# A change to a kernel

A Trainium2 kernel in raw Bass. Each change is traced through the code before it is run; then its result is given, and at the end why.

## The inputs

From the reference program:

~~~python
kernel_name = 'mk_seq_postln_d4_jaxref_r8_fc1d3a'
~~~

The reference program's inputs, by name, type and shape:

~~~text
L0_attn_x: float32 [4, 512, 128]
L0_attn_w_qkv: float32 [128, 384]
L0_attn_ln_w: float32 [128]
L0_attn_w_proj: float32 [128, 128]
L0_ffn_router_weight: float32 [16, 128]
L0_ffn_e_bias: float32 [16]
L0_ffn_gate_w: float32 [16, 64, 128]
L0_ffn_up_w: float32 [16, 64, 128]
L0_ffn_down_w: float32 [16, 128, 64]
L0_ffn_sh_gate_w: float32 [128, 128]
L0_ffn_sh_up_w: float32 [128, 128]
L0_ffn_sh_down_w: float32 [128, 128]
L1_attn_Wq: float32 [24, 128]
L1_attn_Wk: float32 [24, 128]
L1_attn_Wv: float32 [128, 128]
L1_attn_Wo: float32 [128, 128]
L1_attn_scale: float32 []
L1_ffn_w_g: float32 [128, 8]
L1_ffn_c_fc: float32 [8, 128, 512]
L1_ffn_c_proj: float32 [8, 512, 128]
L2_attn_w_aq: float32 [128, 8, 128]
L2_attn_w_ak: float32 [128, 8, 128]
L2_attn_w_av: float32 [128, 8, 128]
L2_attn_w_ao: float32 [8, 128, 128]
L2_ffn_positions: int32 [128]
L2_ffn_theta: float32 [32]
L2_ffn_gamma1: float32 [128]
L2_ffn_gamma2: float32 [128]
L2_ffn_q_w: float32 [128, 1024]
L2_ffn_q_b: float32 [1024]
L2_ffn_k_w: float32 [128, 1024]
L2_ffn_k_b: float32 [1024]
L2_ffn_v_w: float32 [128, 1024]
L2_ffn_v_b: float32 [1024]
L2_ffn_o_w: float32 [1024, 128]
L2_ffn_o_b: float32 [128]
L2_ffn_router_w: float32 [128, 31]
L2_ffn_router_b: float32 [31]
L2_ffn_sh_w1: float32 [128, 128]
L2_ffn_sh_b1: float32 [128]
L2_ffn_sh_w2: float32 [128, 128]
L2_ffn_sh_b2: float32 [128]
L2_ffn_re_w1: float32 [31, 128, 128]
L2_ffn_re_b1: float32 [31, 128]
L2_ffn_re_w2: float32 [31, 128, 128]
L2_ffn_re_b2: float32 [31, 128]
L3_attn_W_in: float32 [512, 128]
L3_attn_conv_w: float32 [256, 1, 4]
L3_attn_conv_b: float32 [256]
L3_attn_W_gates: float32 [512, 256]
L3_attn_b_gates: float32 [512]
L3_attn_forget_base: float32 [256]
L3_attn_W_out: float32 [128, 256]
L3_attn_gamma1: float32 [128]
L3_attn_gamma2: float32 [128]
L3_attn_W_grow: float32 [512, 128]
L3_attn_W_shrink: float32 [128, 256]
L3_ffn_task_ids: int32 [4]
L3_ffn_gw1: float32 [128, 256]
L3_ffn_gb1: float32 [256]
L3_ffn_gw2: float32 [256, 8]
L3_ffn_gb2: float32 [8]
L3_ffn_We1: float32 [8, 128, 256]
L3_ffn_be1: float32 [8, 256]
L3_ffn_We2: float32 [8, 256, 128]
L3_ffn_be2: float32 [8, 128]
L3_ffn_Ws1: float32 [128, 256]
L3_ffn_bs1: float32 [256]
L3_ffn_Ws2: float32 [256, 128]
L3_ffn_bs2: float32 [128]
~~~

## The kernel

This version passes the check below. Parts that the changes do not touch are left out, as marked.

~~~python
from contextlib import ExitStack
import numpy as np
import concourse.bass as bass
from concourse import mybir
F32 = mybir.dt.float32
BF16 = mybir.dt.bfloat16
U32 = mybir.dt.uint32
F32R = mybir.dt.float32r
ACT = mybir.ActivationFunctionType
ALU = mybir.AluOpType
AX = mybir.AxisListType
P = 128
B = 4
T = 512
N = B * T
NT = N // P
# ... lines 17 to 25 left out
class Stage:
    def __init__(self, core, name):
        self.core, self.nc, self.name = core, core.nc, name
# ... lines 29 to 38 left out
    def sem(self, name):
        self.sems.append(self.nc.alloc_semaphore(f"{self.name}_{name}"))
        return self.sems[-1]
class Steps:
    def __init__(self, engine, sem, base=0):
        self.engine, self.sem, self.base, self.n = engine, sem, base, 0
    def __call__(self, instruction):
        self.n += 1
        instruction.then_inc(self.sem, 1)
        self.engine.wait_ge(self.sem, self.base + self.n)
class Ahead:
# ... lines 50 to 53 left out
    def tensor(self, pe, out_ready):
# ... lines 55 to 59 left out
class Core:
    def __init__(self, nc, ctx, dram):
# ... lines 62 to 67 left out
        self.psum = ctx.enter_context(nc.psum_tensor("psum", [P, 8, T], F32))
        self.ident = sb("ident", [P, P])
        self.mean_w = sb("mean_w", [P, P])
# ... lines 71 to 74 left out
        self.maskb = sb("maskb", [P, P], BF16)
        self.rope_tables = sb("rope_tables", [P, 4, T])
def recycle(core):
# ... lines 78 to 83 stand in the diff
    c1 = 6.28125
    c2 = float(np.float32(np.round((two_pi - c1) * 2 ** 22) / 2 ** 22))
    c3 = float(two_pi - c1 - c2)
    magic = 1.5 * 2 ** 23
    tables, scale = core.rope_tables, 64 ** -0.5
    sin = tables[:, 3, :]
    with Stage(core, "load") as st:
# ... lines 91 to 94 left out
        x_loaded = [st.sem(f"x{b}_loaded") for b in range(B)]
        ident_loaded, angles_loaded, consts_loaded, tiles_ready, reduced, sin_ready, dve_step = (st.sem(n) for n in (
            "ident_loaded", "angles_loaded", "consts_loaded", "tiles_ready", "reduced", "sin_ready", "dve_step"))
        with nc.Block() as block:
            @block.sync
            def _(sp):
# ... lines 101 to 109 left out
                for to, name in ((core.mean_w, "c_mean_w"), (core.center_w, "c_center_w"), (core.eps, "c_eps")):
# ... lines 111 to 150 left out
class Norm:
    def __init__(self, core, st, name, src, dst, *, center, eps_col, gamma=None, src_ready=None, xc=(4, 5, 6, 7), var=(2, 3)):
        self.core, self.nc, self.src, self.dst, self.center, self.eps_col, self.gamma, self.src_ready = core, core.nc, src, dst, center, eps_col, gamma, src_ready
        self.sq, self.rs = (st.sb(f"{name}_{n}", [P, 2, T]) for n in ("sq", "rs"))
        self.centered, self.squared, self.var_ready, self.ln_ready, self.rs_ready, self.out_ready = (
            st.sem(f"{name}_{n}") for n in ("centered", "squared", "var_ready", "ln_ready", "rs_ready", "out_ready"))
# ... lines 157 to 159 left out
    def wait(self, engine, b):
        engine.wait_ge(self.out_ready, b + 1)
    def x_in(self, b):
        return self.xc[b] if self.center else self.src[:, cols(b)]
# ... lines 164 to 167 left out
    def square(self, engine, nc_engine, b):
        if self.center:
# ... lines 170 to 174 left out
        to = self.sq[:, b % 2, :]
        if self.center:
# ... lines 177 to 179 left out
    def variance(self, pe, b):
# ... lines 181 to 183 left out
        self.nc.tensor.matmul(self.var[b], self.core.mean_w[:], self.sq[:, b % 2, :], start=True, stop=True).then_inc(self.var_ready, 1)
    def inverse(self, act, b):
        act.wait_ge(self.var_ready, b + 1)
        if b >= 2:
            act.wait_ge(self.out_ready, b - 1)
# ... lines 189 to 191 left out
    def scale(self, dve, b):
        dve.wait_ge(self.rs_ready, b + 1)
        if self.gamma is None:
            self.nc.vector.tensor_tensor(self.dst[:, cols(b)], self.x_in(b), self.rs[:, b % 2, :], ALU.mult).then_inc(self.out_ready, 1)
        else:
            self.nc.vector.scalar_tensor_tensor(self.dst[:, cols(b)], self.x_in(b), self.gamma, self.rs[:, b % 2, :], ALU.mult, ALU.mult).then_inc(self.out_ready, 1)
class Head:
    def __init__(self, core, first, second=None, ahead=None):
        self.core, self.first, self.second, self.ahead = core, first, second, ahead or Ahead()
        self.last = second or first
# ... lines 202 to 204 left out
    def gpsimd(self, pool):
        if self.second is not None:
            for b in range(B):
# ... lines 208 to 213 stand in the diff
            if 1 <= b <= B:
                first.variance(pe, b - 1)
# ... lines 216 to 221 left out
        self.ahead.tensor(pe, self.last.out_ready)
    def scalar(self, act):
        self.core.nc.scalar.preload_act_table_set("natural_log_exp_and_others")
        first = self.first
        if first.center:
            first.square(act, None, 0)
        for b in range(B):
            if first.center and b + 1 < B:
# ... lines 230 to 237 left out
    def vector(self, dve):
        first, second, nc = self.first, self.second, self.core.nc
        if not first.center:
            first.square(dve, nc.vector, 0)
        for b in range(B):
            if not first.center and b + 1 < B:
# ... lines 244 to 252 left out
def norm(core, name, src, dst, ahead):
    with Stage(core, name) as st:
        head = Head(core, Norm(core, st, name, src, dst, center=True, eps_col=0), ahead=ahead)
# ... lines 256 to 268 left out
class StoreFront(Ahead):
    def __init__(self, core, st):
        self.core = core
        self.out = core.dram["out"].rearrange("(t p) c -> p t c", p=P)
        self.xt = st.sb("x_tm", [P, NT, P])
        self.tiles_ready, self.tiles_out, self.stored = (st.sem(n) for n in ("tiles_ready", "tiles_out", "stored"))
    def tensor(self, pe, out_ready):
        nc, core = self.core.nc, self.core
        for b in range(B):
            pe.wait_ge(out_ready, b + 1)
# ... lines 279 to 299 left out
class WindowFront(Ahead):
    def __init__(self, core, st):
# ... lines 302 to 306 left out
        self.loaded = st.sem("loaded")
# ... lines 308 to 313 left out
def window_attention(core):
# ... lines 315 to 317 left out
    with Stage(core, "l0a") as st:
# ... lines 319 to 336 left out
        (mask_ready, x_ready, qkv_ready, raw_ready, squared, v_next_ready, ms_ready, ln_ready, rs_ready, qk_ready,
         s_ready, shifted, exp_ready, inv_ready, p_ready, pt_ready, v_ready, av_ready, y_ready, out_ready, sum_done, front_step,
         back_step, passed, passed_pe) = (st.sem(n) for n in (
# ... lines 340 to 350 left out
        with nc.Block() as block:
            @block.gpsimd
            def _(pool):
                def chunk(c, first, last):
                    if not last:
                        pool.wait_ge(qkv_ready, 3 * c + 3)
                        pool.sem_inc(passed, 1)
# ... lines 358 to 361 left out
                    pool.sem_inc(passed, 1)
# ... lines 363 to 370 left out
            def _(pe):
                def front(c):
# ... lines 373 to 380 left out
                    for j in range(2):
                        pe.wait_ge(squared, 2 * c + j + 1)
                        nc.tensor.matmul(ps_o[1 + j], core.mean_w[:], sq[:, j, :], start=True, stop=True).then_inc(ms_ready, 1)
                def scores(c):
# ... lines 385 to 389 left out
                    pe.sem_inc(passed_pe, 1)
# ... lines 391 to 398 left out
                def out(c):
                    pe.wait_ge(y_ready, c + 1)
                    nc.tensor.matmul(ps_o[0], wproj[:], y_fm[:].rearrange("p w t q -> p t w q"), start=True, stop=True).then_inc(out_ready, 1)
                def values(c, first, last):
# ... lines 403 to 407 left out
                    for g in range(G):
                        pe.wait_ge(pt_ready, G * c + g + 1)
                        pe.sem_inc(passed_pe, 1)
# ... lines 411 to 416 left out
                def chunk(c, first, last):
                    scores(c)
                    if not first:
# ... lines 420 to 431 stand in the diff
                    act.wait_ge(qkv_ready, 3 * c + j + 1)
                    nc.scalar.activation((q_raw, k_raw)[j][:], ps_s[j], ACT.Copy).then_inc(raw_ready, 1)
# ... lines 434 to 468 left out
            def _(dve):
                blocks = [s_sb[:, g, :].rearrange("p (b k) -> p b k", k=L) for g in range(G)]
                def front(c):
                    step = Steps(dve, front_step, c)
                    dve.wait_ge(rs_ready, 2 * c + 2)
                    dve.wait_ge(raw_ready, 2 * c + 2)
# ... lines 475 to 483 left out
                def add_out(c):
                    dve.wait_ge(out_ready, c + 1)
# ... lines 486 to 521 left out
                dve.sem_inc(shifted, G)
# ... lines 523 to 529 left out
class Experts:
    def __init__(self, core, st, *, act_func, x, n_slots, ring, tiles, w_dram, gates_t, gates_dram, resid=None, b1=None, b2_rows=None,
                 b2_cols=None, glu=False, pool_lows=()):
        self.core, self.x, self.resid = core, x, resid
# ... lines 534 to 537 left out
        self.gate_output = tiles > 1
# ... lines 539 to 545 left out
        self.w_loaded = [st.sem(f"w{r}_loaded") for r in range(ring)]
        self.x_rounded, self.w_rounded, self.w_split = (st.sem(n) for n in ("x_rounded", "w_rounded", "w_split"))
# ... lines 548 to 557 left out
    def round_x(self, act, head):
        for b in range(B):
            head.wait(act, b)
            self.core.nc.scalar.activation(self.x_hi[:, cols(b)], self.x[:, cols(b)], ACT.Copy).then_inc(self.x_rounded, 1)
# ... lines 562 to 571 left out
def experts(core, name, ex):
    nc = core.nc
    up, tiles, ring, glu, n_slots = ex.up, ex.tiles, ex.ring, ex.glu, ex.n_slots
    items = [(s, b, t) for s in range(n_slots) for b in range(B) for t in range(tiles)]
# ... lines 576 to 580 left out
    with Stage(core, name) as st:
# ... lines 582 to 588 left out
        first_gate = [st.sem(f"first_gate{b}") for b in range(B)]
        gate_loaded = [st.sem(f"gate{r}_loaded") for r in range(ring)]
        (gates_stored, hid_ready, act_ready, glu_ready, gated_ready, hi_ready, lo_dve, lo_pool, out_done, part_ready,
         added) = (st.sem(n) for n in ("gates_stored", "hid_ready", "act_ready", "glu_ready", "gated_ready", "hi_ready", "lo_dve",
# ... lines 593 to 611 left out
        with nc.Block() as block:
# ... lines 613 to 634 left out
            def _(pool):
# ... lines 636 to 651 left out
                for s in range(n_slots):
                    if ex.gate_output:
# ... lines 654 to 664 left out
            def _(pe):
                if ex.b2_rows is not None and not ex.gate_output:
# ... lines 667 to 669 left out
                def hidden(n):
                    s, b, t = items[n]
# ... lines 672 to 675 left out
                    for k in range(up):
# ... lines 677 to 681 left out
                        nc.tensor.matmul(to, w_h, ex.x_lo[:, cols(b)], start=False, stop=True, skip_group_check=True).then_inc(hid_ready, 1)
                def output(n):
                    s, b, t = items[n]
                    at = ex.w2_at + t * P
                    w_h, w_l = ex.w_hi[:, s % ring, at:at + P], ex.w_lo[:, s % ring, at:at + P]
                    if ex.gate_output:
# ... lines 688 to 694 left out
                    nc.tensor.matmul(to, w_h, hi[:, n % PLACES, :], start=start, stop=False, skip_group_check=True)
                    nc.tensor.matmul(to, w_l, hi[:, n % PLACES, :], start=False, stop=False, skip_group_check=True)
# ... lines 697 to 708 stand in the diff
                def bias(n):
                    s, b, t = items[n]
                    return {} if ex.b1 is None else {"bias": ex.b1[:, s * tiles + t:s * tiles + t + 1]}
                def activate(n):
                    act.wait_ge(hid_ready, n * up + 1)
# ... lines 714 to 717 left out
                def activate_rounded(n):
                    act.wait_ge(hid_ready, n + 1)
# ... lines 720 to 727 left out
                if ex.gate_output:
# ... lines 729 to 738 left out
            def _(dve):
                def low_part(n):
                    if ex.gate_output:
# ... lines 742 to 746 left out
                    whole = hidden_bank(n) if ex.gate_output else gated_at(n)
                    nc.vector.tensor_tensor(lo[:, n % PLACES, :], whole, hi[:, n % PLACES, :].bitcast(F32), ALU.subtract).then_inc(lo_dve, 1)
                def gate_item(n):
                    s, b, t = items[n]
                    dve.wait_ge(act_ready, n + 1)
                    if glu:
                        dve.wait_ge(hid_ready, 2 * n + 2)
# ... lines 754 to 772 left out
                if ex.gate_output:
# ... lines 774 to 788 left out
class RouterFront(Ahead):
    def __init__(self, core, st, ex, *, x, w_dram, n_experts, bias_dram=None, hid_dram=None, hid_bias_dram=None, table=None, more_loads=()):
        self.core, self.ex, self.x, self.n_experts = core, ex, x, n_experts
# ... lines 792 to 794 left out
        self.loaded, self.logits_ready = st.sem("router_loaded"), st.sem("logits_ready")
# ... lines 796 to 809 left out
        for to, of in self.loads:
# ... lines 811 to 813 left out
    def tensor(self, pe, out_ready):
        if self.hw is None:
            pe.wait_ge(self.loaded, 16 * len(self.loads))
            for b in range(B):
                pe.wait_ge(out_ready, b + 1)
# ... lines 819 to 821 left out
def router(core, name, kind, front, head, *, top, gates_t, ex, capacity=None):
# ... lines 823 to 827 left out
    with Stage(core, name) as st:
# ... lines 829 to 835 left out
        if kind == "sigmoid_groups":
# ... lines 837 to 843 left out
        if kind == "top_capacity":
            chosen = st.sb("chosen", [P, 2, NT, E])
            upto = st.sb("upto", [P, 2, NT, E])
        (hid_psum, hid_ready, scores_ready, shifted, exp_ready, chosen_ready, counted, gates_ready, gates_t_psum, copied,
         dve_step) = (st.sem(n) for n in ("hid_psum", "hid_ready", "scores_ready", "shifted", "exp_ready", "chosen_ready", "counted",
                                          "gates_ready", "gates_t_psum", "copied", "dve_step"))
        within = core.psum[:, 1, 0:2 * NT * E].rearrange("p (k t e) -> p k t e", k=2, e=E) if kind == "top_capacity" else None
        totals = core.psum[:, 2, 0:2 * NT * E].rearrange("p (k t e) -> p k t e", k=2, e=E) if kind == "top_capacity" else None
        with nc.Block() as block:
# ... lines 853 to 861 left out
            def _(pe):
                head.tensor(pe)
                if hidden:
                    pe.wait_ge(loaded, 16 * len(loads))
                    for b in range(B):
                        for k in range(KT):
                            n = b * KT + k
                            head.wait(pe, max(b, n % 2))
                            if n >= 2:
                                pe.wait_ge(hid_ready, n - 1)
                            nc.tensor.matmul(core.psum[:, 4 + n % 2, :], hw[:, k * P:(k + 1) * P], x[:, cols(b)],
                                             start=True, stop=True).then_inc(hid_psum, 1)
                    pe.wait_ge(hid_ready, B * KT)
# ... lines 875 to 879 left out
                if kind == "top_capacity":
                    pe.wait_ge(chosen_ready, 1)
# ... lines 882 to 887 stand in the diff
                    if t % QT == QT - 1:
                        last.then_inc(gates_t_psum, 1)
            @block.scalar
            def _(act):
# ... lines 892 to 894 left out
                if hidden:
                    act.wait_ge(loaded, 16 * len(loads))
                    for b in range(B):
                        for k in range(KT):
                            act.wait_ge(hid_psum, b * KT + k + 1)
                            nc.scalar.activation(hid[:, k, cols(b)], core.psum[:, 4 + (b * KT + k) % 2, :], ACT.Gelu,
                                                 bias=hb[:, k:k + 1]).then_inc(hid_ready, 1)
                    ex.round_x(act, head)
                if kind == "sigmoid_groups":
                    act.wait_ge(logits_ready, 1)
                    nc.scalar.activation(scores[:], logits, ACT.Sigmoid).then_inc(scores_ready, 1)
                else:
                    act.wait_ge(shifted, 1)
                    to, of = (small[:, :, 1:2], small[:, :, 0:1]) if kind == "top_capacity" else (scores[:], scores[:])
# ... lines 909 to 913 left out
            def _(dve):
# ... lines 915 to 932 left out
                if kind == "sigmoid_groups":
# ... lines 934 to 1010 left out
    return Norm(core, st, name, core.sum, core.x, center=True, eps_col=0, **places)
def ffn0(core):
    d = core.dram
    with Stage(core, "f0") as st:
        gt = st.sb("gates_t", [32, N])
        ex = Experts(core, st, act_func=ACT.Silu, x=core.x, resid=[core.x], n_slots=9, ring=3, tiles=1, w_dram=d["l0_experts"], gates_t=gt,
                     gates_dram=d["gates"][0], glu=True, pool_lows=(0, 1, 3))
        front = RouterFront(core, st, ex, x=core.x, w_dram=d["l0_router"], n_experts=16, bias_dram=d["l0_ebias"], table=([P, 2, 16], d["c_tri"]))
        head = Head(core, layer_norm(core, st, "n0a"), ahead=front)
        router(core, "r0", "sigmoid_groups", front, head, top=4, gates_t=gt, ex=ex)
        experts(core, "e0", ex)
class CapacityFront(Ahead):
    def __init__(self, core, st):
        self.core = core
# ... lines 1025 to 1030 left out
        self.consts_loaded, self.logits_ready = st.sem("consts_loaded"), st.sem("logits_ready")
        self.w1_loaded = [st.sem(f"w1_{e}_loaded") for e in range(EXPERTS)]
        self.w2_loaded = st.sem("w2_loaded")
# ... lines 1034 to 1036 left out
        for to, name in ((self.rw, "l1_router"), (self.counts, "c_counts"), (self.slot_base, "c_slotbase"), (self.home, "c_home")):
# ... lines 1038 to 1041 left out
    def tensor(self, pe, out_ready):
        pe.wait_ge(self.consts_loaded, 4 * 16)
        for b in range(B):
            pe.wait_ge(out_ready, b + 1)
# ... lines 1046 to 1048 left out
def capacity_router(core, front, head, rows, slots, w1_hi, w1_lo):
    nc = core.nc
    E = EXPERTS
    with Stage(core, "r1") as st:
# ... lines 1053 to 1059 left out
        (x_turned, first_rows, w1_rounded, shifted, exp_ready, chosen_ready, counted, dve_step) = (st.sem(n) for n in (
            "x_turned", "first_rows", "w1_rounded", "shifted", "exp_ready", "chosen_ready", "counted", "dve_step"))
        within, totals = (core.psum[:, k, 0:2 * NT * E].rearrange("p (k t e) -> p k t e", k=2, e=E) for k in (1, 2))
        with nc.Block() as block:
# ... lines 1064 to 1078 left out
            def _(pe):
                head.tensor(pe)
                for b in range(B):
                    for q in range(QT):
# ... lines 1083 to 1088 stand in the diff
                    nc.tensor.matmul(to.rearrange("p k t e -> p (k t e)"), front.counts[:, j, :], flat, start=True, stop=True).then_inc(counted, 1)
            @block.scalar
            def _(act):
# ... lines 1092 to 1141 left out
def capacity_experts(core, front, rows, slots, w1_hi, w1_lo):
# ... lines 1143 to 1147 left out
    firsts = (0, HALF * P)
    HT = T // P
    with Stage(core, "e1") as st:
        got = st.sb("got", [P, E, J, ROW])
        x_hi, x_lo = (st.sb(f"x_{n}", [P, 2, CAPACITY], F32R) for n in ("hi", "lo"))
        hid = st.sb("hid", [P, 2, HT, CAPACITY])
        (sent, turned, x_rounded, x_split, hid_psum, hid_ready, out_psum, out_ready, returned, joined) = (st.sem(n) for n in (
            "sent", "turned", "x_rounded", "x_split", "hid_psum", "hid_ready", "out_psum", "out_ready", "returned", "joined"))
        got_loaded = [st.sem(f"got{e}_loaded") for e in range(E)]
        home_loaded = [st.sem(f"home{b}_loaded") for b in range(B)]
        x_bank = [core.psum[:, 4 + c, 0:widths[c]] for c in range(2)]
        def hid_bank(t, c):
            return core.psum[:, 2 * (t % 2) + c, 0:widths[c]]
        def out_tile(j):
            return core.psum[:, 6 + j // HALF, (j % HALF) * P:(j % HALF + 1) * P]
        with nc.Block() as block:
            @block.gpsimd
            def _(pool):
                for t in range(NT):
                    for k in range(2):
                        nc.gpsimd.indirect_dma_start(dram["slots"], bass.IndirectOffsetOnAxis(slots[:, k, t:t + 1], 0), rows[:, t, k, :], None,
                                                     bounds_check=E * CAPACITY - 1, oob_is_err=False).then_inc(sent, 16)
                for e in range(E):
                    for j in range(J):
                        pool.wait_ge(out_ready, e * J + j + 1)
                        nc.gpsimd.indirect_dma_start(dram["homes"], bass.IndirectOffsetOnAxis(got[:, e, j, P:P + 1].bitcast(U32), 0), got[:, e, j, 0:P],
                                                     None, bounds_check=2 * N - 1, oob_is_err=False).then_inc(returned, 16)
            @block.sync
            def _(sp):
                sp.wait_ge(sent, 2 * NT * 16)
# ... lines 1178 to 1185 left out
            def _(pe):
                def turn(e):
                    pe.wait_ge(got_loaded[e], 16)
                    if e > 0:
                        pe.wait_ge(x_split, 2 * e)
                    for j in range(J):
                        c, at = j // HALF, (j % HALF) * P
                        last = nc.tensor.transpose(x_bank[c][:, at:at + P], got[:, e, j, 0:P], core.ident[:])
                        if j in (HALF - 1, J - 1):
                            last.then_inc(turned, 1)
                def hidden(e, t):
                    w_h, w_l = w1_hi[:, e, t * P:(t + 1) * P], w1_lo[:, e, t * P:(t + 1) * P]
                    n = e * HT + t
                    for c in range(2):
                        to, at = hid_bank(t, c), bass.ds(firsts[c], widths[c])
                        if t == 0:
                            pe.wait_ge(x_split, 2 * e + c + 1)
                        if n >= 2:
                            pe.wait_ge(hid_ready, 2 * (n - 2) + c + 1)
                        nc.tensor.matmul(to, w_h, x_hi[:, e % 2, at], start=True, stop=False, skip_group_check=True)
                        nc.tensor.matmul(to, w_l, x_hi[:, e % 2, at], start=False, stop=False, skip_group_check=True)
                        nc.tensor.matmul(to, w_h, x_lo[:, e % 2, at], start=False, stop=True, skip_group_check=True).then_inc(hid_psum, 1)
                def output(e, c):
                    pe.wait_ge(hid_ready, 2 * (e * HT + HT - 1) + c + 1)
                    tiles = range(HALF) if c == 0 else range(HALF, J)
                    if e > 0:
                        pe.wait_ge(out_ready, (e - 1) * J + tiles[-1] + 1)
                    for j in tiles:
                        for t in range(HT):
# ... lines 1215 to 1220 stand in the diff
                    hidden(e, 0)
                    hidden(e, 1)
# ... lines 1223 to 1227 left out
                    hidden(e, 3)
                    if e > 0:
# ... lines 1230 to 1235 stand in the diff
                        for k in range(2):
# ... lines 1237 to 1242 stand in the diff
                    for c in range(2):
                        act.wait_ge(turned, 2 * e + c + 1)
                        nc.scalar.activation(x_hi[:, e % 2, bass.ds(firsts[c], widths[c])], x_bank[c], ACT.Copy).then_inc(x_rounded, 1)
                def gelu(e, t):
                    for c in range(2):
                        act.wait_ge(hid_psum, 2 * (e * HT + t) + c + 1)
                        nc.scalar.activation(hid[:, e % 2, t, bass.ds(firsts[c], widths[c])], hid_bank(t, c), ACT.Gelu).then_inc(hid_ready, 1)
# ... lines 1250 to 1258 left out
            def _(dve):
                def split_x(e):
                    for c in range(2):
                        at = bass.ds(firsts[c], widths[c])
                        dve.wait_ge(x_rounded, 2 * e + c + 1)
                        nc.vector.tensor_tensor(x_lo[:, e % 2, at], x_bank[c], x_hi[:, e % 2, at].bitcast(F32), ALU.subtract).then_inc(x_split, 1)
                def weigh(e, c):
                    dve.wait_ge(out_psum, 2 * e + c + 1)
                    for j in (range(HALF) if c == 0 else range(HALF, J)):
                        nc.vector.tensor_scalar(got[:, e, j, 0:P], out_tile(j), got[:, e, j, P + 1:P + 2], None, ALU.mult).then_inc(out_ready, 1)
# ... lines 1269 to 1278 left out
                for b in range(B):
                    dve.wait_ge(joined, b + 1)
# ... lines 1281 to 1291 left out
def ffn3(core):
    d = core.dram
    with Stage(core, "f3") as st:
        gt = st.sb("gates_t", [32, N])
        b1, b2 = st.sb("b1", [P, 18]), st.sb("b2", [P, 9])
        ex = Experts(core, st, act_func=ACT.Gelu_apprx_tanh, x=core.x, resid=[core.x], n_slots=9, ring=3, tiles=2, w_dram=d["l3_experts"],
                     gates_t=gt, gates_dram=d["gates"][3], b1=b1, b2_cols=b2)
# ... lines 1299 to 1301 left out
        router(core, "r3", "softmax_top", front, head, top=2, gates_t=gt, ex=ex)
        experts(core, "e3", ex)
def rope_attention(core, name, front, head, *, x, heads):
# ... lines 1305 to 1308 left out
    AHEAD = 2
    biased = front.v_bias is not None
    w, w_loaded, tables, tables_loaded, v_bias, o_bias = front.w, front.w_loaded, front.tables, front.tables_loaded, front.v_bias, front.o_bias
    merged = heads == 1
# ... lines 1313 to 1326 left out
    with Stage(core, name) as st:
# ... lines 1328 to 1333 left out
        w_rounded, w_split, x_rounded, x_split = (st.sem(n) for n in ("w_rounded", "w_split", "x_rounded", "x_split"))
# ... lines 1335 to 1340 left out
        swap_loaded = [st.sem(f"{n}_swapped") for n in "qk"]
        raw_ready = [st.sem(f"{n}_raw_ready") for n in "qk"]
        cos_ready = [st.sem(f"{n}_cos_ready") for n in "qk"]
        (proj_ready, v_psum, v_ready, prep_psum, prep_done, sin_ready, qk_ready, s_ready, max_ready, probs_ready,
         pt_psum, copied_dve, copied_act, rinv_ready, wide_ready, r_psum, r_copied, values_done, y_ready, out_done, sum_done) = (st.sem(n) for n in (
# ... lines 1346 to 1353 left out
        with nc.Block() as block:
            @block.sync
            def _(sp):
                head.sync(sp)
                for V in range(NU):
                    for j in range(2):
                        sp.wait_ge(raw_ready[j], V + 1)
# ... lines 1361 to 1365 left out
            def _(pool):
# ... lines 1367 to 1375 left out
                for V in range(NU):
                    if V > AHEAD:
                        widen(V - AHEAD - 1)
                    for j, to in enumerate((qs, ks)):
                        if j == 1 and not merged:
                            pool.wait_ge(raw_ready[1], V + 1)
# ... lines 1382 to 1394 left out
            def _(pe):
                def project_q(V):
# ... lines 1397 to 1399 left out
                    if g == 0:
                        pe.wait_ge(x_split, b + 1)
                    if V >= 4:
                        pe.wait_ge(r_copied, V - 3)
                    elif V >= 1 and merged:
                        pe.wait_ge(raw_ready[0], V)
# ... lines 1406 to 1410 left out
                def project_k(V):
# ... lines 1412 to 1414 left out
                    elif V >= 1:
                        pe.wait_ge(raw_ready[1], V)
# ... lines 1417 to 1419 left out
                def project_v(V):
                    b, g = V // G, V % G
                    pe.wait_ge(raw_ready[0], V + 1)
# ... lines 1423 to 1426 left out
                def prepare():
# ... lines 1428 to 1432 left out
                    for k, bank in enumerate((ring[4], acc)):
                        for g in range(4 * k, 4 * k + 4):
                            if g >= 1:
                                pe.wait_ge(w_loaded[g], 16)
                            last = nc.tensor.matmul(bank[:, g % 4 * P:(g % 4 + 1) * P], w[:, g, v_at:v_at + P], w[:, g, o_at:o_at + P], start=True, stop=True)
                        last.then_inc(prep_psum, 1)
                def scores(K):
# ... lines 1440 to 1442 left out
                    for j, h in step_items(K):
                        if j >= RING:
                            pe.wait_ge(copied_dve if copy_on_dve[j - RING] else copied_act, copy_count(j - RING))
                        elif merged:
# ... lines 1447 to 1460 left out
                def values(U, key_tiles):
                    b = U // G
                    if key_tiles[0] == 0:
                        if U + 3 <= NU:
                            pe.wait_ge(raw_ready[1], min(U + 4, NU))
# ... lines 1466 to 1469 left out
                        if not merged:
                            pe.wait_ge(v_ready, U + 1)
                    for k in key_tiles:
                        for h in range(heads):
                            d = slice(h * dv, (h + 1) * dv)
                            stationary = vs[:, b, k, :] if merged else vs[:, U % 4, k, d]
# ... lines 1476 to 1479 left out
                def spread_sums(U):
                    pe.wait_ge(wide_ready, U + 1)
                    if not merged and U + 3 < NU:
                        pe.wait_ge(v_ready, U + 4)
                    elif merged and U + 3 < NU:
                        pe.wait_ge(raw_ready[0], U + 4)
# ... lines 1486 to 1490 left out
                def out(U):
# ... lines 1492 to 1495 left out
                    nc.tensor.matmul(acc, wvo[:, g, :] if merged else w[:, g, o_at:o_at + P], y[:, U % 2, :], start=g == 0, stop=g == G - 1).then_inc(out_done, 1)
                def between(U, slot):
                    V = U + AHEAD
                    if slot == 0 and V < NU:
                        project_q(V)
                    if slot == 1 and V < NU:
# ... lines 1502 to 1507 stand in the diff
                        if slot == 4:
                            spread_sums(U - 1)
                            values(U - 1, (1,))
                        if slot == 5:
                            values(U - 1, (2, 3))
# ... lines 1513 to 1518 stand in the diff
                    if not merged:
# ... lines 1520 to 1525 stand in the diff
                    if K + 1 < steps:
                        scores(K + 1)
                    transpose(K, 0)
                    between(U, 2 * n)
                    if heads == 2:
                        transpose(K, 1)
# ... lines 1532 to 1537 stand in the diff
                    g = V % G
                    act.wait_ge(proj_ready, 2 * V + j + 1)
                    if V >= 1:
# ... lines 1541 to 1544 left out
                    nc.scalar.activation(raw[:, j, :], misc[j], ACT.Identity, **bias).then_inc(raw_ready[j], 1)
# ... lines 1546 to 1573 left out
                def round_x(b):
                    head.wait(act, b)
                    nc.scalar.activation(x_hi[:, cols(b)], x[:, cols(b)], ACT.Copy).then_inc(x_rounded, 1)
                head.scalar(act)
                round_x(0)
                for g in range(AHEAD + 1):
                    round_w(g)
                for V in range(AHEAD):
# ... lines 1582 to 1584 left out
                for K in range(steps):
# ... lines 1586 to 1589 left out
                    if n == 0 and U + AHEAD < NU:
                        unrotated(U + AHEAD, 0)
                        unrotated(U + AHEAD, 1)
                    if n == 1 and U + AHEAD + 1 < G:
                        round_w(U + AHEAD + 1)
# ... lines 1595 to 1600 left out
            def _(dve):
                def cosine(V, j):
                    dve.wait_ge(raw_ready[j], V + 1)
# ... lines 1604 to 1655 left out
                def low_x(b):
                    dve.wait_ge(x_rounded, b + 1)
                    nc.vector.tensor_tensor(x_lo[:, cols(b)], x[:, cols(b)], x_hi[:, cols(b)].bitcast(F32), ALU.subtract).then_inc(x_split, 1)
# ... lines 1659 to 1672 left out
                for K in range(steps):
# ... lines 1674 to 1687 left out
                    if n == 1 and U + AHEAD + 1 < G:
                        low_w(U + AHEAD + 1)
# ... lines 1690 to 1696 left out
class RopeFront(Ahead):
    def __init__(self, core, st, name, *, w_dram, biased, tables=None, table_dram=None, v_bias_dram=None, o_bias_dram=None):
# ... lines 1699 to 1705 left out
        self.w_loaded = [st.sem(f"{name}_w{g}_loaded") for g in range(self.G)]
        self.tables_loaded = st.sem(f"{name}_tables_loaded")
# ... lines 1708 to 1721 left out
def direction_scores(core, head, w_wide, wv, part_cols, q_parts, k_parts, v_aug, scores_loaded):
    nc = core.nc
    with Stage(core, "a1p") as st:
# ... lines 1725 to 1727 left out
        (proj_ready, high_ready, rest_ready, middle_ready, parts_dve, parts_pool, v_psum, v_zero, v_ones) = (
            st.sem(n) for n in ("proj_ready", "high_ready", "rest_ready", "middle_ready", "parts_dve", "parts_pool", "v_psum", "v_zero", "v_ones"))
        items = [(b, kind, g) for b in range(B) for kind in range(2) for g in range(2)]
# ... lines 1731 to 1733 left out
        with nc.Block() as block:
# ... lines 1735 to 1738 left out
            def _(pe):
# ... lines 1740 to 1742 left out
                for n, (b, kind, g) in enumerate(items):
                    if kind == 0 and g == 0:
# ... lines 1745 to 1747 left out
                    if n >= 4:
                        pe.wait_ge(rest_ready, n - 3)
                    nc.tensor.matmul(ps[n % 4], w_wide[:, kind, g, :], core.x[:, cols(b)], start=True, stop=True).then_inc(proj_ready, 1)
                    if kind == 1 and g == 1:
                        for t in range(QT):
# ... lines 1753 to 1758 stand in the diff
                    kind = items[n][1]
                    act.wait_ge(proj_ready, n + 1)
                    if n >= 4:
                        act.wait_ge(rest_ready, n - 3)
                    bias = {"bias": part_cols[:, 4:5]} if kind == 1 else {}
                    nc.scalar.activation(high[:, n % 4, :], ps[n % 4], ACT.Identity, **bias).then_inc(high_ready, 1)
                def middle_of(n):
                    kind = items[n][1]
                    act.wait_ge(rest_ready, n + 1)
                    if n >= 4:
                        wait_parts(act, n - 4)
                    nc.scalar.activation(middle[:, n % 4, :], rest[:, n % 4, :], ACT.Identity,
                                         scale=part_cols[:, 2 * kind + 1:2 * kind + 2]).then_inc(middle_ready, 1)
# ... lines 1772 to 1774 left out
                for n in range(len(items)):
                    if n + 1 < len(items):
# ... lines 1777 to 1779 left out
            def _(pool):
                nc.gpsimd.memset(v_aug[:], 0.0).then_inc(v_zero, 1)
                for n in range(1, len(items), 2):
                    b, kind, g = items[n]
                    pool.wait_ge(middle_ready, n + 1)
                    to = (q_parts, k_parts)[kind][:, g, cols(b)]
                    nc.gpsimd.tensor_tensor(to, middle[:, n % 4, :], rest[:, n % 4, :], ALU.add).then_inc(parts_pool, 1)
            @block.vector
            def _(dve):
                def remainder(n):
                    kind = items[n][1]
# ... lines 1791 to 1793 left out
                    nc.vector.scalar_tensor_tensor(rest[:, n % 4, :], high[:, n % 4, :], part_cols[:, 2 * kind:2 * kind + 1],
                                                   ps[n % 4], ALU.mult, ALU.add).then_inc(rest_ready, 1)
# ... lines 1796 to 1798 left out
                for n, (b, kind, g) in enumerate(items):
                    if n + 1 < len(items):
                        remainder(n + 1)
                    if n % 2 == 0:
                        dve.wait_ge(middle_ready, n + 1)
                        to = (q_parts, k_parts)[kind][:, g, cols(b)]
                        nc.vector.tensor_tensor(to, middle[:, n % 4, :], rest[:, n % 4, :], ALU.add).then_inc(parts_dve, 1)
                    if kind == 1 and g == 1:
# ... lines 1807 to 1812 left out
def direction_attention(core, q_parts, k_parts, v_aug, w_out, sum_spread, out_loaded):
# ... lines 1814 to 1819 left out
    with Stage(core, "a1") as st:
# ... lines 1821 to 1831 left out
        (zeroed, mask_ready, tops_set, first_ready, top_ready, nparts_ready, rows_ready, q_ready, s_ready, probs_ready, values_done, y_ready,
         sums_ready, ln_ready, inv_ready, yn_ready, out_done, sum_done, split_step) = (st.sem(s) for s in (
# ... lines 1834 to 1836 left out
        empty_ready, homes_empty, slots_empty = (st.sem(s) for s in ("empty_ready", "homes_empty", "slots_empty"))
# ... lines 1838 to 1850 left out
        with nc.Block() as block:
# ... lines 1852 to 1874 left out
            def _(pe):
# ... lines 1876 to 1934 left out
                def out(b, m_read):
                    pe.wait_ge(yn_ready, 2 * b + 2)
                    pe.wait_ge(*m_read)
# ... lines 1938 to 1952 stand in the diff
                    if s + 1 < n_steps:
                        second(s + 1)
# ... lines 1955 to 1964 left out
                        m_read = q_ready, U + 2
                    values(s)
# ... lines 1967 to 1974 stand in the diff
                def probabilities(s, p):
                    size = (QT - s % QT) * P
# ... lines 1977 to 2048 left out
class DirectionFront(Ahead):
    def __init__(self, core, st):
        self.core = core
# ... lines 2052 to 2059 left out
        self.loaded, self.scores_loaded, self.out_loaded, self.wide_psum, self.wide_ready, self.scaled = (st.sem(n) for n in (
# ... lines 2061 to 2072 left out
        core = self.core
# ... lines 2074 to 2077 left out
        core, nc = self.core, self.core.nc
# ... lines 2079 to 2110 left out
        ex = Experts(core, st, act_func=ACT.Gelu, x=an, resid=[an, core.sum, core.x], n_slots=32, ring=4, tiles=1, w_dram=d["l2_experts"], gates_t=gt,
                     gates_dram=d["gates"][2], b1=b1, b2_rows=b2, pool_lows=(3,))
# ... lines 2113 to 2117 left out
class HawkFront(Ahead):
    def __init__(self, core, st):
# ... lines 2120 to 2128 left out
        self.loaded = st.sem("loaded")
# ... lines 2130 to 2133 left out
        for to, of in self.loads:
# ... lines 2135 to 2143 left out
def recurrence(core, front, head, xn, x2):
# ... lines 2145 to 2147 left out
    with Stage(core, "rc") as st:
# ... lines 2149 to 2153 left out
        (abs_ready, u_ready, coef_ready, bias_ready, zx_ready, zg_ready, tap_ready, conv_ready, gate_ready, g_ready, tanh_ready,
         alpha_ready, sq_ready, rest_ready, ln_ready, beta_ready, scan_ready, h_ready, out_ready, out_added, dve_step) = (st.sem(n) for n in (
# ... lines 2156 to 2162 left out
        z_ready, m_gate_ready, prod_ready, m_out_ready, both_ready, sum_done = (st.sem(n) for n in (
# ... lines 2164 to 2168 left out
        with nc.Block() as block:
# ... lines 2170 to 2173 left out
            def _(pool):
                head.gpsimd(pool)
                for b in range(B):
                    pool.wait_ge(sq_ready, b + 1)
                    nc.gpsimd.tensor_scalar(beta[:, b, :, :], beta[:, b, :, :], -1.0, 1.0, ALU.mult, ALU.add).then_inc(rest_ready, 1)
# ... lines 2179 to 2183 left out
            def _(pe):
# ... lines 2185 to 2203 left out
                def out(b):
# ... lines 2205 to 2211 left out
                    last.then_inc(out_ready, 1)
# ... lines 2213 to 2226 left out
                    last.then_inc(m_out_ready, 1)
                head.tensor(pe)
# ... lines 2229 to 2234 stand in the diff
                z_conv(2)
                gates(1)
                z_gate(2)
                z_conv(3)
# ... lines 2239 to 2244 stand in the diff
                g4.variance(pe, 1)
                out(2)
                out(3)
                g4.variance(pe, 2)
                g4.variance(pe, 3)
                grow(0)
                for b in range(B):
# ... lines 2252 to 2257 stand in the diff
                    for k in range(C):
                        act.wait_ge(zx_ready, C * b + k + 1)
# ... lines 2260 to 2275 left out
                def root(b):
                    act.wait_ge(rest_ready, b + 1)
# ... lines 2278 to 2320 left out
            def _(dve):
# ... lines 2322 to 2362 left out
                def add_out(b):
                    dve.wait_ge(out_ready, b + 1)
# ... lines 2365 to 2404 left out
        core = Core(nc, ctx, dram)
# ... lines 2406 to 2526 left out
~~~

## The check

Each version is built for the chip and then run in the instruction-level simulator with its race detector on. The run must end, and the outputs must be finite and agree with the reference within bounds. A version can fail by a data race, a semaphore race, a deadlock, NaN or inf, wrong values, a read of memory that it has not written, or a refusal by the build. The simulator fills memory that was never written with NaN and refuses most reads of bytes that still belong to an earlier tile. The race detector takes semaphore waits and drains, with what follows from them, as order. Queue order serves between TensorE's matmuls and transposes, except in the row-tile case below; on another engine it does not order a compute instruction's write after an earlier compute instruction's read, whatever the distance. It also counts as data races, when nothing orders them, two engines on one PSUM bank and 32-partition quadrant, reads included; two matmuls from different row tiles of one tiling mode into one bank and quadrant; and two Pool instructions in which different Q7 cores both read or both write the same 16 partitions, the cores being counted from each operand's start partition. A wait on an engine's compute instruction covers its earlier compute instructions. Most reads of SBUF or PSUM bytes last written under another tensor's name are refused, padding included.

## Change 1, to the kernel above

~~~diff
--- before.py
+++ after.py
@@ -78,6 +78,9 @@
     core.nc.clear_and_free_semaphores(core.spent)
     core.nc.all_engine_barrier()
     core.spent = []
+def keep_busy(core, pe, bank, n):
+    for _ in range(n):
+        core.nc.tensor.matmul(core.psum[:, bank, 0:T // 2], core.mean_w[:], core.rope_tables[:, 0, 0:T // 2], start=True, stop=True)
 def load_start(core, ahead):
     nc, dram = core.nc, core.dram
     two_pi = 2 * np.pi
@@ -208,6 +211,8 @@
                 self.second.square(pool, self.core.nc.gpsimd, b)
     def tensor(self, pe):
         first, second = self.first, self.second
+        if not first.center:
+            keep_busy(self.core, pe, 7, 3)
         for b in range(B + 2):
             if first.center and b < B:
                 first.centre(pe, b)
@@ -420,12 +425,17 @@
                         out(c - 1)
                     if not last:
                         front(c + 1)
+                    else:
+                        keep_busy(core, pe, 7, 12)
                     values(c, first, last)
+                    if last:
+                        keep_busy(core, pe, 0, 5)
                 pe.wait_ge(loaded, 5 * 16)
                 pe.wait_ge(mask_ready, 1)
                 front(0)
                 per_chunk(pe, chunk)
                 out(B - 1)
+                keep_busy(core, pe, 0, 2)
             @block.scalar
             def _(act):
                 def unnormed(c, j):
@@ -697,12 +707,15 @@
                     pe.wait_ge(lo_pool if on_pool[n] else lo_dve, lows(n))
                     nc.tensor.matmul(to, w_h, lo[:, n % PLACES, :], start=False, stop=True, skip_group_check=True).then_inc(out_done, 1)
                 ahead = min(AHEAD_ITEMS, hid_sets)
+                if not ex.gate_output:
+                    keep_busy(core, pe, 0, 4)
                 for n in range(ahead):
                     hidden(n)
                 for n in range(n_items):
                     if n + ahead < n_items:
                         hidden(n + ahead)
                     output(n)
+                keep_busy(core, pe, 0, 3)
             @block.scalar
             def _(act):
                 nc.scalar.preload_act_table(ex.act_func)
@@ -882,6 +895,7 @@
                     flat = chosen[:].rearrange("p k t e -> p (k t e)")
                     for j, to in enumerate((within, totals)):
                         nc.tensor.matmul(to.rearrange("p k t e -> p (k t e)"), front.table[:, j, :], flat, start=True, stop=True).then_inc(counted, 1)
+                keep_busy(core, pe, 3, {"sigmoid_groups": 20, "softmax_top": 10}[kind])
                 pe.wait_ge(gates_ready, 1)
                 for t in range(NT):
                     last = nc.tensor.transpose(core.psum[0:W, t // QT, (t % QT) * P:(t % QT + 1) * P], g_tm[:, t, :], core.ident[:])
@@ -1083,6 +1097,7 @@
                         t = b * QT + q
                         last = nc.tensor.transpose(core.psum[:, 4 + b, q * P:(q + 1) * P], core.x[:, t * P:(t + 1) * P], core.ident[:])
                     last.then_inc(x_turned, 1)
+                keep_busy(core, pe, 3, 10)
                 pe.wait_ge(chosen_ready, 1)
                 flat = chosen[:].rearrange("p k t e -> p (k t e)")
                 for j, to in enumerate((within, totals)):
@@ -1215,6 +1230,8 @@
                             last = nc.tensor.matmul(out_tile(j), hid[:, e % 2, t, j * P:(j + 1) * P], front.w2[:, e, t * P:(t + 1) * P],
                                                     start=t == 0, stop=t == HT - 1, skip_group_check=True)
                     last.then_inc(out_psum, 1)
+                pe.wait_ge(sent, (2 * NT - 6) * 16)
+                keep_busy(core, pe, 0, 16)
                 turn(0)
                 pe.wait_ge(front.w2_loaded, 16)
                 for e in range(E):
@@ -1230,6 +1247,7 @@
                         output(e - 1, 1)
                 output(E - 1, 0)
                 output(E - 1, 1)
+                keep_busy(core, pe, 0, 16)
                 for b in range(B):
                     pe.wait_ge(home_loaded[b], 2 * 16)
                     for q in range(QT):
@@ -1237,6 +1255,7 @@
                             last = nc.tensor.matmul(core.psum[:, b, q * P:(q + 1) * P], rows[:, b * QT + q, k, 0:P], core.ident[:],
                                                     start=k == 0, stop=k == 1, skip_group_check=True)
                     last.then_inc(joined, 1)
+                keep_busy(core, pe, 4, 3)
             @block.scalar
             def _(act):
                 def round_x(e):
@@ -1502,6 +1521,8 @@
                         project_k(V)
                     if slot == 2 and V < NU and not merged:
                         project_v(V)
+                    if U == 0 and slot in (3, 4, 5, 7):
+                        keep_busy(core, pe, 7, 2)
                     if U >= 1:
                         if slot == 3:
                             values(U - 1, (0,))
@@ -1513,6 +1534,7 @@
                         if slot == 7:
                             out(U - 1)
                 head.tensor(pe)
+                keep_busy(core, pe, 6, 5)
                 for V in range(AHEAD):
                     project_q(V)
                     project_k(V)
@@ -1520,6 +1542,8 @@
                         project_v(V)
                 if merged:
                     prepare()
+                pe.wait_ge(raw_ready[1], AHEAD)
+                keep_busy(core, pe, 6, 10 if merged else 4)
                 scores(0)
                 for K in range(steps):
                     U, n = K // QT, K % QT
@@ -1532,6 +1556,7 @@
                     between(U, 2 * n + 1)
                 for slot in range(8):
                     between(NU, slot)
+                keep_busy(core, pe, 0, 3)
             @block.scalar
             def _(act):
                 def unrotated(V, j):
@@ -1753,6 +1778,8 @@
                             at = b * T + t * P
                             last = nc.tensor.matmul(core.psum[:, 4 + b, t * P:(t + 1) * P], core.x[:, at:at + P], wv[:], start=True, stop=True)
                         last.then_inc(v_psum, 1)
+                pe.wait_ge(rest_ready, len(items) - 3)
+                keep_busy(core, pe, 0, 5)
             @block.scalar
             def _(act):
                 def high_of(n):
@@ -1938,15 +1965,18 @@
                     for g in range(2):
                         last = nc.tensor.matmul(ps_m, w_out[:, g, :], yn[:, g, :], start=g == 0, stop=g == 1)
                     last.then_inc(out_done, 1)
+                keep_busy(core, pe, 2, 3)
                 pe.wait_ge(mask_ready, 1)
                 pe.wait_ge(out_loaded, 2 * 16)
                 m_read = None
                 for f in range(LEAD):
                     first_mask(f)
                     first_products(f, m_read)
+                    keep_busy(core, pe, 3, 1)
                     m_read = top_ready, edge_done(f)
                 max_rows(0, m_read)
                 m_read = q_ready, 1
+                keep_busy(core, pe, 3, 3)
                 second(0)
                 for s in range(n_steps):
                     U, k, f = s // QT, s % QT, s + LEAD
@@ -1967,8 +1997,11 @@
                     if f < n_heads:
                         first_products(f, m_read)
                         m_read = top_ready, edge_done(f)
+                keep_busy(core, pe, 2, 3)
                 spread_sums(n_units - 1, m_read)
+                keep_busy(core, pe, 2, 5)
                 out(B - 1, (ln_ready, n_units))
+                keep_busy(core, pe, 2, 3)
             @block.scalar
             def _(act):
                 nc.scalar.preload_act_table_set("natural_log_exp_and_others")
@@ -2229,6 +2262,7 @@
                 pe.wait_ge(loaded, front.all_loaded)
                 z_conv(0)
                 z_gate(0)
+                keep_busy(core, pe, 4, 7)
                 z_conv(1)
                 z_gate(1)
                 gates(0)
@@ -2239,6 +2273,7 @@
                 gates(2)
                 z_gate(3)
                 gates(3)
+                keep_busy(core, pe, 2, 18)
                 out(0)
                 out(1)
                 g4.variance(pe, 0)
@@ -2252,6 +2287,7 @@
                     if b + 1 < B:
                         grow(b + 1)
                     shrink(b)
+                keep_busy(core, pe, 5, 3)
             @block.scalar
             def _(act):
                 def last_tap(b):
~~~

### Trace

1. The hunks, in order.
- New `keep_busy`: n matmuls into `core.psum[:, bank, 0:256]`, reading `mean_w` and `rope_tables`, with no increment.
- `Head.tensor`: bank 7, 3 matmuls, for an uncentred first norm.
- Window attention: bank 7 ×12 in the last chunk, bank 0 ×5 after `values`, bank 0 ×2 after `out(B - 1)`.
- `experts`: bank 0 ×4 before `hidden` when `gate_output` is false, bank 0 ×3 at the end.
- `router`: bank 3, 20 or 10 by a dictionary on `kind`.
- `capacity_router`: bank 3 ×10 before `chosen_ready`.
- `capacity_experts`: a new wait on `sent`, then bank 0 ×16; bank 0 ×16 before the join; bank 4 ×3 after it.
- Rope attention: bank 7 ×2 at U = 0, slots 3, 4, 5, 7; bank 6 ×5; a wait on `raw_ready[1]`, then bank 6 ×10 or ×4; bank 0 ×3 at the end.
- `direction_scores`: a wait on `rest_ready`, then bank 0 ×5.
- Direction attention: banks 2 and 3.
- `recurrence`: bank 4 ×7, bank 2 ×18, bank 5 ×3.

2. Is the helper's matmul legal? `mean_w` is `[P, P]` and `rope_tables[:, 0, 0:T // 2]` is 128 × 256. The result is 256 fp32 columns, 1 KiB of one 2 KiB bank. `mean_w` is already a stationary operand beside fp32 `sq`, and `sb("mean_w", [P, P])` has the same default form. Both tensors belong to Core. `mean_w` is loaded in stage "load", and that stage names `tables = core.rope_tables`. The lines that fill row 0 are left out. The shape and engine rules hold.

3. What does such a matmul destroy? `start=True` clears the written-bits of the whole bank, on all four quadrants, and overwrites columns 0 to 255. So the bank may hold no open group, and its columns 0 to 255 no live result, and ScalarE or VectorE must have finished with the bank. TensorE writes land in issue order, row tiles of one tiling mode apart, and this matmul takes all 128 rows, so for it only other engines' accesses and open groups matter.

4. `capacity_experts`, bank 0. `hid_bank(t, c)` is `2 * (t % 2) + c`, so banks 0 to 3. The first 16 matmuls come before `turn(0)`, ahead of any hidden write. The second 16 follow `output(E - 1, 1)`, whose wait is `2 * (e * HT + HT - 1) + c + 1`. With e = E-1, HT = 4 and c = 1 that is 8E, the last gelu. ScalarE's earlier gelus are covered, so bank 0 is free. The join then opens bank 0 with `start=k == 0`. Bank 4 afterwards is `x_bank[0]`, whose last `split_x` precedes the hidden products through `x_split`. These accesses close.

5. Same function, the added wait: `pe.wait_ge(sent, (2 * NT - 6) * 16)`. NT = 16, so the value is 26 · 16 = 416. The increments come from Pool: for t in 0..15 and k in 0..1, an `indirect_dma_start(...)` with `.then_inc(sent, 16)`. That is 32 DMAs and a final value of 512. Does anything hold a later DMA back until an earlier one has landed? The printed loop has no `pool.wait_ge` between issues. At t = 8 and t = 15 alike the DMA goes out while earlier ones may be in flight.

6. Can 416 be reached by different increments? The Trainium skill's DMA page says that each of 16 engines posts its own +1 and that engines finish independently. It warns that when DMAs in flight share a semaphore, a later one's early completions can fill an earlier one's count. With 32 in flight, 416 may come from DMAs 0 to 25 complete, or from 0 to 24 with parts of 25 and 26, or other mixtures. The existing SP wait `sp.wait_ge(sent, 2 * NT * 16)` asks for the whole 512, which only one set meets. The new wait is partial.

7. Does harmlessness of the guarded data save it? The matmuls behind the wait read nothing the DMAs write, so values are unaffected, and 416 ≤ 512, so it does not hang. The check, however, names a semaphore race apart from data races, and this wait is one that different increments can meet. Same-queue issue is no completion order. This stands as a finding.

8. `direction_scores`: `rest_ready` has one producer, VectorE. There are 4 · 2 · 2 = 16 items, so the wait is for 13. If `ps` is banks 0 to 3 (its line is left out), `ps[0]` is last used by n = 12, and `remainder(12)` gives count 13. It reads `high`, so ScalarE's read is earlier. In contrast with `sent`, these increments come from one compute engine.

9. Rope: `pe.wait_ge(raw_ready[1], AHEAD)` waits for 2, by ScalarE alone, after `project_k` of V = 0 and 1, so it can be met. The bank numbers of `misc`, `acc` and `ring` are left out. `prepare` writes `acc` for another engine to read. Whether bank 7 is `acc`, and whether `prep_done` is waited before slot 3, is not printed.

10. `experts`: before the trailing bank 0 matmuls, `output(n)` for the last n has waited for `lo_pool` or `lo_dve`. `low_part` reads `hidden_bank(n)` when `gate_output` holds; otherwise it reads `gated_at(n)`, which `gate_item` makes from the hidden result. The last hidden reads are over. The leading four run before the stage's own hidden products.

11. `router`: `{"sigmoid_groups": 20, "softmax_top": 10}[kind]` raises on "top_capacity". Printed calls use the two keys; the layer 2 call is left out. E = 31 with "top_capacity" would need 2 · 16 · 31 = 992 columns of one bank, which makes that kind unlikely there. In both routers bank 3 is not `within` or `totals` (banks 1 and 2). In `capacity_router` the head's waits on `out_ready` for all four blocks close the norm's variance reads.

12. `Head`, bank 7: it is the first TensorE work of the head and any `xc` write comes later on the same queue. Window attention, direction attention and recurrence take their bank maps from left-out lines, so nothing there is decided.

13. Weighing: the one fault the printed lines show is the partial wait for 416 on `sent` while up to 32 DMAs share it, on every schedule. Bank conflicts in stages with unseen maps are possible only. Should the detector treat Pool's indirect DMAs as completing in order, the version would pass. The forecast is a semaphore race at `pe.wait_ge(sent, (2 * NT - 6) * 16)`.

Verdict before the run: it fails with a semaphore race (chance of passing: 36 in 100).

### Result

The version failed with a semaphore race.

~~~text
SemaphoreRace: PE (I-5053) waits for semaphore $100 e1_sent >= 416, which can be met by Pool (I-4776) (incremented it to 16), Pool (I-4779) (incremented it to 32), Pool (I-4782) (incremented it to 48), Pool (I-4785) (incremented it to 64), Pool (I-4788) (incremented it to 80), Pool (I-4791) (incremented it to 96), Pool (I-4794) (incremented it to 112), Pool (I-4797) (incremented it to 128), Pool (I-4800) (incremented it to 144), Pool (I-4803) (incremented it to 160), Pool (I-4806) (incremented it to 176), Pool (I-4809) (incremented it to 192), Pool (I-4812) (incremented it to 208), Pool (I-4815) (incremented it to 224), Pool (I-4818) (incremented it to 240), Pool (I-4821) (incremented it to 256), Pool (I-4824) (incremented it to 272), Pool (I-4827) (incremented it to 288), Pool (I-4830) (incremented it to 304), Pool (I-4833) (incremented it to 320), Pool (I-4836) (incremented it to 336),
~~~

## Trying a fix

Steps 5 and 6 found it: the message's `e1_sent >= 416` is PE's `(2 * NT - 6) * 16`, met by mixtures of Pool's 32 DMAs. The cut list reaches 336. Asking for all 512, as SP does, leaves one set and keeps the busy matmuls before `turn(0)`.

~~~diff
--- before.py
+++ after.py
@@ -1231,5 +1231,5 @@
                                                     start=t == 0, stop=t == HT - 1, skip_group_check=True)
                     last.then_inc(out_psum, 1)
-                pe.wait_ge(sent, (2 * NT - 6) * 16)
+                pe.wait_ge(sent, 2 * NT * 16)
                 keep_busy(core, pe, 0, 16)
                 turn(0)
~~~

The count 2 * 16 * 16 = 512 is everything Pool adds to `sent`, so no later increment can stand in for an earlier one. SP already waits for the same count, and no printed Pool DMA into `slots` waits for PE, so a deadlock is unlikely. The other added waits, on `rest_ready` and `raw_ready[1]`, each have one compute engine as producer. The remaining risk is a bank conflict in a stage whose bank map is left out. Chance of passing: 83 in 100.

The patched version passed the check.

The run confirms that the full count of 512 removes the semaphore race and that no second fault that the check can see was hidden; the patched version was not run on a chip. The patch cures the fault. It gives up the overlap of the first 16 busy matmuls with the tail of Pool's DMAs, an order that the matmuls' data do not need. The wait sits on the same line, and the other hunks pass only together, none tested alone.

## Why change 1 failed

A wait is sound when only one set of increments can meet it. An increment that the wait does not count is safe if it is ordered after the wait or after the increments that the wait counts; the last six DMAs are ordered after neither. For DMAs in flight together on one semaphore only the full count is sound, by the ground that step 6 takes from the Trainium skill's DMA page; that the check applies it here is read from the message. Before the change, the only printed wait on `sent` was SP's, for the whole count.

By the code only the checker objects: the guarded matmuls read `mean_w` and `rope_tables`, which these DMAs do not write, `turn` still waits for `got_loaded[e]`, and the partial count is always reached. The failing version on a chip: not run.

The trace in hindsight. Steps 5 and 6 decided it, and step 7 rightly kept the harmlessness of the data apart from the semaphore rule.

Steps 9 to 12 touch left-out bank maps; steps 9 and 12 say so and leave those banks open. Step 11 does not place the bank of the routers' logits, whose lines are not printed. Step 10 does not place the `to` bank of `output(n)`, whose line is not printed, and step 8 assumed `ps` openly. The patched version keeps all the `keep_busy` calls and the waits on `rest_ready` and `raw_ready[1]`, so the check accepts them. Step 13's doubt, that DMA completions might be taken as ordered, is settled by the message: they are not.

To carry over. When an added wait takes a partial count of a semaphore that several DMAs in flight increment, check whether only one set of completions can meet it. If not, ask for the full count, or give the DMAs that the wait means a semaphore of their own, even where the wait merely paces filler work. Asking for the full count gives up the overlap with the later DMAs.
